# Regrouped expert batches, an earlier and shorter softmax-shift path in attention, and a deeper load pipeline in the expert phase

A Trainium2 kernel in Tile, reviewed for correctness before it was run.

## The reference

~~~python
import numpy as np
import jax
import jax.numpy as jnp
def _softmax(x, axis=-1):
    return jax.nn.softmax(x, axis=axis)
def _gelu(x):
    return jax.nn.gelu(x, approximate=True)
def _silu(x):
    return jax.nn.silu(x)
def _sigmoid(x):
    return jax.nn.sigmoid(x)
def _layernorm(x, axis=-1, eps=1e-05):
    m = jnp.mean(x, axis=axis, keepdims=True)
    v = jnp.var(x, axis=axis, keepdims=True)
    return (x - m) / jnp.sqrt(v + eps)
def _scatter_add(tgt, idx, src, axis=0):
    return tgt.at[idx].add(src)
def _segment_sum(src, seg, n):
    return jax.ops.segment_sum(src, seg, n)
kernel_name = 'mk_adaln_d1_jaxref_r8_812131'
def setup_inputs(seed: int=0):
    np.random.seed(seed)
    _w = jnp.asarray
    def _L0_attn_setup():
        import jax, jax.numpy as jnp
        import numpy as np
        DIM = 128
        HEADS = 16
        HEAD_DIM = DIM // HEADS
        def apply_rope(x):
            B, S, H, D = x.shape
            half = D // 2
            freqs = 1.0 / 10000.0 ** (jnp.arange(half, dtype=jnp.float32) / half)
            pos = jnp.arange(S, dtype=jnp.float32)
            angles = pos[:, None] * freqs[None, :]
            sin = jnp.sin(angles)[None, :, None, :]
            cos = jnp.cos(angles)[None, :, None, :]
            x1, x2 = (x[..., :half], x[..., half:])
            return jnp.concatenate([x1 * cos - x2 * sin, x1 * sin + x2 * cos], axis=-1)
        key = jax.random.key(seed)
        ks = jax.random.split(key, 5)
        x = jax.random.normal(ks[0], (2, 256, DIM), dtype=jnp.float32)
        s = 1.0 / np.sqrt(DIM)
        qkv_w = jax.random.uniform(ks[1], (3 * DIM, DIM), minval=-s, maxval=s, dtype=jnp.float32)
        qkv_b = jax.random.uniform(ks[2], (3 * DIM,), minval=-s, maxval=s, dtype=jnp.float32)
        proj_w = jax.random.uniform(ks[3], (DIM, DIM), minval=-s, maxval=s, dtype=jnp.float32)
        proj_b = jax.random.uniform(ks[4], (DIM,), minval=-s, maxval=s, dtype=jnp.float32)
        return {'x': x, 'qkv_w': qkv_w, 'qkv_b': qkv_b, 'proj_w': proj_w, 'proj_b': proj_b}
    _L0_attn_in = _L0_attn_setup()
    def _L0_ffn_setup():
        import jax, jax.numpy as jnp
        import numpy as np
        NUM_EXPERTS = 160
        TOP_K = 8
        ROUTED_SCALE = 2.5
        HIDDEN = 128
        INTER = 64
        key = jax.random.key(seed)
        ks = jax.random.split(key, 7)
        B, S = (1, 256)
        return {'hidden_states': jax.random.normal(ks[0], (B, S, HIDDEN), dtype=jnp.float32), 'router_w': jax.random.normal(ks[1], (NUM_EXPERTS, HIDDEN), dtype=jnp.float32) * 0.02, 'expert_bias': jnp.zeros((NUM_EXPERTS,), dtype=jnp.float32), 'w_gate': jax.random.normal(ks[2], (NUM_EXPERTS, INTER, HIDDEN), dtype=jnp.float32) * 0.02, 'w_down': jax.random.normal(ks[3], (NUM_EXPERTS, HIDDEN, INTER), dtype=jnp.float32) * 0.02, 'w_gate_shared': jax.random.normal(ks[4], (INTER, HIDDEN), dtype=jnp.float32) * 0.02, 'w_down_shared': jax.random.normal(ks[5], (HIDDEN, INTER), dtype=jnp.float32) * 0.02}
    _L0_ffn_in = _L0_ffn_setup()
    _L0_c = _w((lambda *s: np.random.randn(*s).astype(np.float32) * 0.05)(16, 128))
    _L0_wmod = _w((lambda *s: np.random.randn(*s).astype(np.float32) * 0.05)(128, 6 * 128) * 128 ** (-0.5))
    _d = {'L0_attn_x': _L0_attn_in['x'], 'L0_attn_qkv_w': _L0_attn_in['qkv_w'], 'L0_attn_qkv_b': _L0_attn_in['qkv_b'], 'L0_attn_proj_w': _L0_attn_in['proj_w'], 'L0_attn_proj_b': _L0_attn_in['proj_b'], 'L0_ffn_router_w': _L0_ffn_in['router_w'], 'L0_ffn_expert_bias': _L0_ffn_in['expert_bias'], 'L0_ffn_w_gate': _L0_ffn_in['w_gate'], 'L0_ffn_w_down': _L0_ffn_in['w_down'], 'L0_ffn_w_gate_shared': _L0_ffn_in['w_gate_shared'], 'L0_ffn_w_down_shared': _L0_ffn_in['w_down_shared'], 'L0_c': _L0_c, 'L0_wmod': _L0_wmod}
    _x0 = _d['L0_attn_x']
    _d['L0_attn_x'] = jax.random.normal(jax.random.fold_in(jax.random.key(seed), 1), (16, 512, 128), dtype=_x0.dtype)
    del _x0
    return _d
def reference(L0_attn_x, L0_attn_qkv_w, L0_attn_qkv_b, L0_attn_proj_w, L0_attn_proj_b, L0_ffn_router_w, L0_ffn_expert_bias, L0_ffn_w_gate, L0_ffn_w_down, L0_ffn_w_gate_shared, L0_ffn_w_down_shared, L0_c, L0_wmod):
    def _L0_attn_ref(x, qkv_w, qkv_b, proj_w, proj_b):
        import jax, jax.numpy as jnp
        import numpy as np
        DIM = 128
        HEADS = 16
        HEAD_DIM = DIM // HEADS
        def apply_rope(x):
            B, S, H, D = x.shape
            half = D // 2
            freqs = 1.0 / 10000.0 ** (jnp.arange(half, dtype=jnp.float32) / half)
            pos = jnp.arange(S, dtype=jnp.float32)
            angles = pos[:, None] * freqs[None, :]
            sin = jnp.sin(angles)[None, :, None, :]
            cos = jnp.cos(angles)[None, :, None, :]
            x1, x2 = (x[..., :half], x[..., half:])
            return jnp.concatenate([x1 * cos - x2 * sin, x1 * sin + x2 * cos], axis=-1)
        B, S, D = x.shape
        qkv = x @ qkv_w.T + qkv_b
        q, k, v = jnp.split(qkv, 3, axis=-1)
        q = q.reshape(B, S, HEADS, HEAD_DIM)
        k = k.reshape(B, S, HEADS, HEAD_DIM)
        v = v.reshape(B, S, HEADS, HEAD_DIM)
        q = apply_rope(q)
        k = apply_rope(k)
        scale = 1.0 / np.sqrt(HEAD_DIM)
        attn = jnp.einsum('bqhd,bkhd->bhqk', q, k) * scale
        mask = jnp.triu(jnp.ones((S, S), dtype=bool), k=1)
        attn = jnp.where(mask[None, None], -1000000000.0, attn)
        attn = jax.nn.softmax(attn, axis=-1)
        out = jnp.einsum('bhqk,bkhd->bqhd', attn, v).reshape(B, S, D)
        return out @ proj_w.T + proj_b
    def _L0_ffn_ref(hidden_states, router_w, expert_bias, w_gate, w_down, w_gate_shared, w_down_shared):
        import jax, jax.numpy as jnp
        import numpy as np
        NUM_EXPERTS = 160
        TOP_K = 8
        ROUTED_SCALE = 2.5
        HIDDEN = 128
        INTER = 64
        B, S, H = hidden_states.shape
        x = hidden_states.reshape(-1, H)
        T = x.shape[0]
        logits = x @ router_w.T + expert_bias[None, :]
        probs = jax.nn.sigmoid(logits)
        top_w, top_idx = jax.lax.top_k(probs, TOP_K)
        top_w = top_w / (jnp.sum(top_w, axis=-1, keepdims=True) + 1e-09)
        top_w = top_w * ROUTED_SCALE
        combine = jnp.zeros((T, NUM_EXPERTS), dtype=x.dtype)
        combine = combine.at[jnp.arange(T)[:, None], top_idx].set(top_w)
        h1 = jax.nn.silu(jnp.einsum('th,eih->eti', x, w_gate))
        h1w = h1 * combine.T[:, :, None]
        routed = jnp.einsum('eti,ehi->th', h1w, w_down)
        shared = jax.nn.silu(x @ w_gate_shared.T) @ w_down_shared.T
        return (routed + shared).reshape(B, S, H)
    x = L0_attn_x
    mod = (_silu(L0_c) @ L0_wmod).reshape(L0_c.shape[0], 6, 1, -1)
    sa, ca, ga, sb, cb, gb = (mod[:, 0], mod[:, 1], mod[:, 2], mod[:, 3], mod[:, 4], mod[:, 5])
    ga = (2 * (ga >= 0) - 1) * jnp.maximum(jnp.abs(ga), 0.25)
    gb = (2 * (gb >= 0) - 1) * jnp.maximum(jnp.abs(gb), 0.25)
    h = _layernorm(x, axis=-1) * (1 + ca) + sa
    x = x + ga * _L0_attn_ref(h, L0_attn_qkv_w, L0_attn_qkv_b, L0_attn_proj_w, L0_attn_proj_b)
    h = _layernorm(x, axis=-1) * (1 + cb) + sb
    x = x + gb * _L0_ffn_ref(h, L0_ffn_router_w, L0_ffn_expert_bias, L0_ffn_w_gate, L0_ffn_w_down, L0_ffn_w_gate_shared, L0_ffn_w_down_shared)
    return x
_drawn_inputs = setup_inputs
def setup_inputs(seed=0):
    import zlib
    import numpy as np
    out = dict(_drawn_inputs(seed))
    spreads = {'L0_ffn_expert_bias': (0.0, 0.8)}
    factors = {'L0_attn_qkv_w': 5.559,
     'L0_attn_qkv_b': 6.662,
     'L0_attn_proj_w': 4.401,
     'L0_attn_proj_b': 4.331,
     'L0_ffn_router_w': 8.0,
     'L0_ffn_w_gate': 8.0,
     'L0_ffn_w_down': 8.0,
     'L0_ffn_w_gate_shared': 8.0,
     'L0_ffn_w_down_shared': 8.0,
     'L0_c': 3.022,
     'L0_wmod': 2.897}
    for name, (base, spread) in spreads.items():
        noise = np.random.default_rng([zlib.crc32(name.encode()), seed]).standard_normal(out[name].shape)
        drawn = base * np.exp(spread * noise) if base else spread * noise
        out[name] = jnp.asarray(drawn.astype(out[name].dtype))
    for name, factor in factors.items():
        out[name] = (out[name] * factor).astype(out[name].dtype)
    return out
~~~

## The kernel before

This version passed the check below.

Parts that the change does not touch are left out, as marked.

~~~python
from contextlib import ExitStack
from collections import deque
from types import SimpleNamespace
import concourse.bass as bass
import concourse.tile as tile
from concourse import mybir
from concourse._compat import with_exitstack
FP = mybir.dt.float32
BF = mybir.dt.bfloat16
I32 = mybir.dt.int32
AF = mybir.ActivationFunctionType
ALU = mybir.AluOpType
AX = mybir.AxisListType
PSUM = bass.MemoryType.PSUM
SA, CA, GA, SB, CB, GB = range(6)
NB = 16
S = 512
D = 128
P = 128
NBLK = S // P
H = 16
HD = 8
HP = 32
GH = P // HP
NG = H // GH
NREP = 4
MROW = 96
VW = 168
E = 160
I = 64
NC = E * I // P
GROUPS = (7, 7, 2)
TOPK = 8
FAR = 1e30
TINY = 1e-30
LAG = 5
PACE, PACE_SLOTS = 1.55, 0.7
AFTER, LATER, AHEAD, SLACK = 0.8, 4.0, 3.0, 3.0
URGENT = 3
EPS = 1e-5
TOPK_EPS = 1e-9
ROUTED = 2.5
SCALE = HD ** -0.5
def slot_blocks(batches):
    return TOPK * NBLK * batches + NC
NKM = slot_blocks(max(GROUPS))
def heads_of(v):
    return v[:, :, 0 : H * (HD + 1)].rearrange("p n (h e) -> p n h e", e=HD + 1)
@with_exitstack
def block_kernel(ctx: ExitStack, tc: tile.TileContext, t: dict, out: bass.AP):
    nc = tc.nc
    PE, SP = mybir.EngineType.PE, mybir.EngineType.SP
    ctx.enter_context(
        tc.manual_schedule(engines={PE, SP, mybir.EngineType.Activation, mybir.EngineType.DVE})
    )
    const = ctx.enter_context(tc.tile_pool(name="const", bufs=1))
    sb = ctx.enter_context(tc.tile_pool(name="sb", bufs=1))
    now = SimpleNamespace(ps=None, pairs=3)
    steps = Steps()
    vec, act = Counted(nc.vector, steps, "vec"), Counted(nc.scalar, steps, "act")
    def load(name, shape, dt=FP, rows=False, pool=const):
        dst = pool.tile(shape, dt, tag=name, name=name)
        nc.sync.dma_start(out=dst, in_=t[name].partition_broadcast(P) if rows else t[name])
        return dst
    def mm(out_, lhsT, rhs, start=True, stop=True, share=1):
        steps.last = nc.tensor.matmul(out_, lhsT=lhsT, rhs=rhs, start=start, stop=stop).ins
        n = 1
        for d in rhs.shape[1:]:
            n *= d
        steps.work(max(n, 64) * (4 if rhs.dtype == FP else 1) / share / 2400)
    def turned(out_, in_, ident):
# ... lines 72 to 74 left out
    def fetch_x(b):
        xs[b] = sb.tile([P, NBLK, D], FP, tag="x", name="x", bufs=5)
        nc.sync.dma_start(out=xs[b], in_=t["x"][b].rearrange("(n p) d -> p n d", p=P))
    fetch_x(0)
    with tc.tile_pool(name="pmod", bufs=1, space=PSUM) as pp, tc.tile_pool(
        name="smod", bufs=1
    ) as sp:
        mod = modulation(nc, t, const, pp, sp)
        wproj = load("wprojT", [D, D])
        bv, bproj = load("bv", [D, 1], pool=sp), load("bproj", [D, 1], pool=sp)
        bias_e = load("bias_e", [1, E], pool=sp)
        gated = const.tile([D, NB], FP, tag="gated", name="gated")
        pb_ = pp.tile([D, 1], FP)
# ... lines 88 to 90 left out
        bias3 = const.tile([3, E], BF, tag="bias3", name="bias3")
        three_ = sp.tile([1, 3, E], BF)
# ... lines 93 to 96 left out
        for i in range(3):
            nc.sync.dma_start(out=bias3[i : i + 1, :], in_=three_[:, i, :])
    attn = ExitStack()
    sa = attn.enter_context(tc.tile_pool(name="attn", bufs=1))
    now.ps = attn.enter_context(tc.tile_pool(name="attn_ps", bufs=1, space=PSUM))
    c = SimpleNamespace(
        ident=load("ident", [P, P]),
        wqk=load("wqk", [D, 2, 2, D], pool=sa),
        bqk=load("bqk", [D, 2, 2], pool=sa),
        turn=load("turn", [D, 2, S], pool=sa),
        wv=load("wvT", [D, D], pool=sa),
        identb=load("identb", [P, P], BF),
        mask_q=load("mask_q", [P, 2, P], BF, pool=sa),
        mask_k=load("mask_k", [P, 2, P], BF, pool=sa),
        wproj=wproj,
        onesb=load("onesb", [P, P], BF),
    )
    def load_rest():
        c.wrout = load("wroutT", [D, E])
        c.wgs = load("wgsT", [D, I])
        c.wds = load("wdsT", [I, D])
        c.bias_p = load("bias_p", [NC, 2])
        c.ones = load("ones", [P, 1])
        c.earlier = load("earlier", [P, P], BF)
        c.many = load("many", [1, P], BF)
        c.pairs = load("pairs", [NC, 2, NC])
        c.spread = load("spread", [NC, 2, E])
        c.table = load("table", [P, 2, NKM])
    eps = const.tile([P, 1], FP, tag="eps", name="eps")
    nc.vector.memset(eps, EPS)
    minus = const.tile([P, 1], FP, tag="minus", name="minus")
    nc.vector.memset(minus, -1.0)
    zeros = const.tile([P, 2, D], FP, tag="zeros", name="zeros")
    nc.vector.memset(zeros, 0.0)
    def bank2():
        return now.ps.tile([P, 2, S], FP, tag="s", name="s", bufs=now.pairs)
    def bank(shape=None, dt=FP):
        return now.ps.tile(shape or [P, S], dt, tag="o", name="o", bufs=1)
    stat = const.tile([P, 2, NB * NBLK, 2], FP, tag="stat", name="stat")
    def moments(kind, b, blocks):
        for j in blocks:
            six = sb.tile([P, 6], FP, tag="six", name="six", bufs=2)
            vec.bn_stats(six, xs[b][:, j, :])
            vec.bn_aggr(stat[:, kind, b * NBLK + j, :], six)
    def invert(kind, b):
        s = stat[:, kind, b * NBLK : (b + 1) * NBLK, 1]
        act.activation(s, s, AF.Ln, bias=eps)
        act.activation(s, s, AF.Exp, scale=-0.5)
    def offsets(kind, b):
        m = stat[:, kind, b * NBLK : (b + 1) * NBLK, 0]
        s = stat[:, kind, b * NBLK : (b + 1) * NBLK, 1]
        vec.scalar_tensor_tensor(m, m, -1.0, s, ALU.mult, ALU.mult)
    def normalize(y, kind, b):
        for j in range(NBLK):
            n = b * NBLK + j
            act.activation(
                y[:, j, :],
                xs[b][:, j, :],
# ... lines 155 to 158 left out
    NO_SYNC = mybir.DependencyInfo(mybir.DependencyClass.NoSync, mybir.DependencyReason.DATA)
    SYNC = mybir.DependencyInfo(mybir.DependencyClass.Sync, mybir.DependencyReason.DATA)
    fence = const.tile([1, 8], FP, tag="fence", name="fence")
    behind = []
    def in_order(ins):
        if behind:
            tc.add_manual_dep(ins, behind[-1].name, NO_SYNC, reason="order of issue")
        behind.append(ins)
    def paced():
        mark = nc.gpsimd.memset(fence, 0.0).ins
        if steps.last is not None:
            tc.add_manual_dep(mark, steps.last.name, SYNC, reason="pace")
        in_order(mark)
    def side(op, *args):
        in_order(getattr(nc.gpsimd, op)(*args).ins)
        return LATER
    reps = []
    for i in range(NREP):
        pair = [
            sa.tile([P, GH, S], BF, tag=f"{side_}rep{i}", name=f"{side_}rep{i}") for side_ in "qk"
        ]
        for rep in pair:
            (in_order(nc.gpsimd.memset(rep, 0.0).ins) if i else nc.vector.memset(rep, 0.0))
        ones_ = pair[1][MROW : MROW + 3]
        (in_order(nc.gpsimd.memset(ones_, 1.0).ins) if i else nc.vector.memset(ones_, 1.0))
        reps.append(pair)
    vs = [sa.tile([P, NBLK, VW], FP, tag=f"v{i}", name=f"v{i}") for i in range(3)]
    for v in vs:
        in_order(nc.gpsimd.memset(v, 0.0).ins)
        in_order(nc.gpsimd.memset(heads_of(v)[:, :, :, HD : HD + 1], 1.0).ins)
    parts = [tc.dram_tile([2, NG, 3 * HD, GH * S], BF, name=f"parts{i}") for i in range(3)]
    done = {}
    def prepare(b):
# ... lines 192 to 198 left out
        xn = sa.tile([P, NBLK, D], FP, tag="xn", name="xn")
# ... lines 200 to 204 left out
        hT = sa.tile([D, S], FP, tag="hT", name="hT")
        act.activation(
            hT, pt, AF.Identity, bias=mod[:, SA, b : b + 1], scale=mod[:, CA, b : b + 1]
        )
        for work in (rotate(b, 0, hT), rotate(b, 1, hT), values(b, hT)):
            steps.add(3, work, AFTER)
        yield
    def rotate(b, side_, hT):
        pq = bank2()
        rot = sa.tile([P, 2, S], FP, tag="rot", name="rot", bufs=2)
# ... lines 215 to 228 left out
        three = sa.tile([P, 3, S], BF, tag="three", name="three", bufs=2)
        act.copy(three[:, 0, :], r)
        yield
        yield side("tensor_tensor", r, r, three[:, 0, :], ALU.subtract)
        act.copy(three[:, 1, :], r)
        yield
        yield side("tensor_tensor", three[:, 2, :], r, three[:, 1, :], ALU.subtract)
        to = parts[b % 3]
        for i in range(3):
            if side_ == 0:
                out_ = to[0].rearrange("g (d i) t -> (g d) i t", i=3)[:, i, :]
            else:
                out_ = to[1][:, HD * i : HD * (i + 1), :]
            nc.sync.dma_start(out=out_, in_=three[:, i, :])
        done[b] = done.get(b, 0) + 1
    def values(b, hT):
        pv = bank2()[:, 0, :].rearrange("p (j d) -> p j d", d=D)
        for j in range(NBLK):
            mm(pv[:, j, :], hT[:, j * P : (j + 1) * P], c.wv)
        act.copy(
            heads_of(vs[b % 3])[:, :, :, 0:HD], pv.rearrange("p j (h d) -> p j h d", d=HD)
        )
        done[b] = done.get(b, 0) + 1
        yield
    def fetch(gg):
        b, g = divmod(gg, NG)
        q, k = (rep[0 : 9 * HD].rearrange("r h t -> r (h t)") for rep in reps[gg % NREP])
        of = parts[b % 3]
        nc.sync.dma_start(out=k, in_=of[1, g].unsqueeze(1).broadcast_to([3 * HD, 3, GH * S]))
        for j in range(3):
            nc.sync.dma_start(out=q[3 * HD * j : 3 * HD * (j + 1)], in_=of[0, g])
    def scores(gg, heads, spans, keys):
        q, k = reps[gg % NREP]
        s = bank2().rearrange("p a t -> p (a t)").rearrange("p (h t) -> p h t", h=len(heads))
        n_bank = len(heads) // 2
        for a, h in enumerate(heads):
            for m, (i, c0) in enumerate(spans):
                first = m == 0 and a % n_bank == 0
                blk = slice(i * P, (i + 1) * P)
                if keys:
                    mm(s[:, a, c0 : c0 + S - P * i], k[:, h, blk], q[:, h, i * P : S], first, False)
                else:
                    n = P * (i + 1)
                    mm(
                        s[:, a, c0 : c0 + n], q[0:MROW, h, blk], k[0:MROW, h, 0:n], first, False
                    )
        mask = c.mask_k if keys else c.mask_q
        for a in range(2):
            if len(heads) == 4:
                c0 = 0 if keys else P
                mm(s[:, 2 * a : 2 * a + 2, c0 : c0 + P], c.identb, mask, False, True)
            elif len(spans) == 2:
                c0 = 0 if keys else 2 * P
                to = s[:, a, c0 : c0 + 2 * P].rearrange("p (n t) -> p n t", n=2)
                mm(to, c.identb, mask, False, True)
            else:
                c0 = 0 if keys else S - P
                mm(s[:, a, c0 : c0 + P], c.identb, mask[:, 0, :], False, True)
        return s
    mins = {}
    def maxima(gg, heads, spans):
        if gg not in mins:
            mins[gg] = sa.tile([P, NBLK, GH], FP, tag="mins", name="mins", bufs=3)
        s = scores(gg, heads, spans, False)
        for i, c0 in spans:
            vec.tensor_reduce(
                mins[gg][:, i, heads.start : heads.stop],
                s[:, :, c0 : c0 + P * (i + 1)],
                AX.X,
                ALU.max,
                negate=True,
            )
    MAXIMA = (
        (range(0, 2), ((3, 0),)),
        (range(2, 4), ((3, 0),)),
        (range(0, 2), ((2, 0), (0, 3 * P))),
        (range(2, 4), ((2, 0), (0, 3 * P))),
        (range(0, 4), ((1, 0),)),
    )
    def shift(gg):
        m = mins.pop(gg)
        ms = sa.tile([P, NBLK, 3, GH], BF, tag="ms", name="ms", bufs=2)
        act.copy(ms[:, :, 0, :], m)
        yield
        vec.tensor_tensor(m, m, ms[:, :, 0, :], ALU.subtract)
        act.copy(ms[:, :, 1, :], m)
        yield
        vec.tensor_tensor(ms[:, :, 2, :], m, ms[:, :, 1, :], ALU.subtract)
        yield "o"
        pm = bank([3 * GH, S], BF)
        for j in range(NBLK):
            turned(pm[:, j * P : (j + 1) * P], ms[:, j].rearrange("p i h -> p (i h)"), c.identb)
        mT = sa.tile([3 * GH, S], BF, tag="mT", name="mT", bufs=2)
        act.copy(mT, pm)
        q = reps[gg % NREP][0]
        for i in range(3):
            nc.sync.dma_start(out=q[MROW + i : MROW + i + 1], in_=mT[GH * i : GH * (i + 1), :])
        shifted.add(gg)
    shifted = set()
    WEIGHTS = {0: (0, 0), 3: (1, 0), 1: (1, P), 2: (2, 0)}
    EXPS = (
        (range(0, 2), ((0, 0),)),
        (range(2, 4), ((0, 0),)),
        (range(0, 2), ((3, 0), (1, P))),
        (range(2, 4), ((3, 0), (1, P))),
        (range(0, 4), ((2, 0),)),
    )
    pts = [
        sa.tile([P, GH, n], FP, tag=f"pT{i}", name=f"pT{i}") for i, n in enumerate((S, S, 2 * P))
    ]
    def exponentials(gg, heads, spans):
        s = scores(gg, heads, spans, True)
        pT = pts[WEIGHTS[spans[0][0]][0]]
        act.activation(pT[:, heads.start : heads.stop, :], s, AF.Exp, scale=SCALE)
    def weighted(gg, i, av):
        b, g = divmod(gg, NG)
        which, c0 = WEIGHTS[i]
        for r in range(GH):
            at = (GH * g + r) * (HD + 1)
            mm(
                av[HP * r : HP * (r + 1), i * P : S],
                vs[b % 3][:, i, at : at + HP],
                pts[which][:, r, c0 : c0 + S - P * i],
                i == 0,
                i == 2,
                share=GH,
            )
    def collect(g, avs, att):
        pt = bank()
        for j in range(NBLK):
            turned(pt[:, j * P : (j + 1) * P], avs[:, j * P : (j + 1) * P], c.ident)
        wide_ = pt.rearrange("p (j h d) -> p j h d", j=NBLK, d=HP)
        rs = sb.tile([P, NBLK, GH], FP, tag="rs", name="rs")
        vec.reciprocal(rs, wide_[:, :, :, HD])
        n = HD * GH
        vec.tensor_tensor(
            att[:, :, g * n : (g + 1) * n].rearrange("p j (h d) -> p j h d", d=HD),
            wide_[:, :, :, 0:HD],
            rs.unsqueeze(3).broadcast_to([P, NBLK, GH, HD]),
            ALU.mult,
        )
    def project(b, att):
# ... lines 371 to 373 left out
        aT = sb.tile([D, S], FP, tag="gT", name="aT")
        act.copy(aT, pt)
        yield
        py = bank2()[:, 0, :]
        mm(py, c.wproj, aT)
        yT = sb.tile([D, S], FP, tag="gT", name="yT")
        act.activation(
            yT, py, AF.Identity, bias=gated[:, b : b + 1], scale=mod[:, GA, b : b + 1]
        )
# ... lines 383 to 386 left out
        vec.tensor_tensor(xs[b], xs[b], pt.rearrange("p (j d) -> p j d", d=D), ALU.add)
        nc.sync.dma_start(out=rest[b], in_=xs[b])
    rest = [tc.dram_tile([P, NBLK, D], FP, name=f"rest{b}") for b in range(NB)]
    rows = [tc.dram_tile([P, NBLK, D], FP, name=f"rows{b}") for b in range(NB)]
    class Group:
        def __init__(self, g):
            self.g, self.size, self.first = g, GROUPS[g], sum(GROUPS[:g])
            self.tb = NBLK * self.size
            self.nk = slot_blocks(self.size)
            self.nq = self.nk // 4
            self.scale = sb.tile([P, self.tb], FP, tag=f"scale{g}", name="scale")
            self.idx = sb.tile([P, self.tb, TOPK], I32, tag=f"idx{g}", name="idx")
            self.shift = sb.tile([P, self.nk, 2], FP, tag=f"shift{g}", name="shift")
            self.pid = sb.tile([1, self.nq, 9], I32, tag=f"pid{g}", name="pid")
# ... lines 401 to 403 left out
        def clear(self, k):
            view = self.xg.rearrange("(p n) d -> p n d", p=P)[:, k : k + 4, :]
            nc.sync.dma_start(
                out=view.rearrange("p (a n) d -> p a n d", a=2),
                in_=zeros.unsqueeze(1).broadcast_to([P, 2, 2, D]),
            )
    def route(gr, i):
        b = gr.first + i
        for j in range(0, NBLK, 2):
            moments(1, b, (j, j + 1))
# ... lines 414 to 418 left out
        row = sb.tile([P, 2, D], FP, tag="row", name="row")
        act.copy(row, pr)
        yield
        offsets(1, b)
        yield
        h = sb.tile([P, NBLK, D], FP, tag="h", name="h")
# ... lines 425 to 429 left out
        yield side("tensor_tensor", h, h, row[:, 0:1, :].broadcast_to(full), ALU.add) + 1.5
        nc.sync.dma_start(out=rows[b], in_=h)
        pt = bank2()[:, 0, :]
        for j in range(NBLK):
            turned(pt[:, j * P : (j + 1) * P], h[:, j, :], c.ident)
        hT = sb.tile([D, S], FP, tag="hT2", name="hT2")
        act.copy(hT, pt)
        yield
        pl = bank2()[:, :, 0 : 2 * E]
# ... lines 439 to 442 left out
        key = sb.tile([P, NBLK, E], FP, tag="prob", name="prob")
        act.activation(
            key.rearrange("p (a j) e -> p a (j e)", a=2), pl, AF.Exp, scale=-1.0
        )
        act.activation(key, key, AF.Identity, bias=minus, scale=-1.0)
        yield
        top = sb.tile([P, NBLK, TOPK], FP, tag="top", name="top")
# ... lines 450 to 456 left out
        m = sb.tile([P, NBLK, E], BF, tag="m", name="m", bufs=max(GROUPS) + 2)
# ... lines 458 to 460 left out
        before = sb.tile([P, E], BF, tag="before", name="before", bufs=max(GROUPS) + 3)
        if i == 0:
            vec.memset(before, 0.0)
            gr.before.append(before)
            before = sb.tile([P, E], BF, tag="before", name="before", bufs=max(GROUPS) + 3)
        two = sb.tile([P, 2, E], BF, tag="two", name="two")
# ... lines 467 to 477 left out
    def place(gr):
        tmp = lambda shape, dt, tag: sb.tile(shape, dt, tag=tag, name=tag)
# ... lines 480 to 506 left out
        for n, col in enumerate((3, 0)):
            mm(pb, num[:, col : col + 1], c.spread[:, n, :], n == 0, n == 1)
        first = tmp([1, 2, E], I32, "first")
        digits = tmp([1, 2, E], BF, "digits")
        vec.tensor_scalar(first[:, 0, :], pb, 1.0, None, ALU.add)
        vec.tensor_scalar(first[:, 1, :], first[:, 0, :], 255, None, ALU.bitwise_and)
        vec.tensor_scalar(first[:, 0, :], first[:, 0, :], 8, None, ALU.logical_shift_right)
        vec.tensor_copy(digits, first)
        yield "o"
        pair = tmp([NC, 2, NKM], FP, "of")
# ... lines 517 to 534 left out
        for i in range(gr.size):
# ... lines 536 to 539 left out
            for j in range(NBLK):
# ... lines 541 to 543 left out
                for n, (w, r) in enumerate(terms):
                    to = pk[:, j // 2, j % 2 * E : (j % 2 + 1) * E]
                    mm(to, w, r, j % 2 == 0 and n == 0, j % 2 == 1 and n == len(terms) - 1)
            vec.tensor_tensor(
                key.rearrange("p (a j) e -> p a (j e)", a=2),
# ... lines 549 to 566 left out
        yield "o"
        lim = gr.shift[:, :nk, :]
        for a in range(2):
            pl = bank([P, nk])
# ... lines 571 to 582 left out
    def look_ahead():
        if scatters:
            gr, i = scatters.popleft()
            h = sb.tile([P, NBLK, D], FP, tag="hs", name="hs", bufs=2)
            nc.sync.dma_start(out=h, in_=rows[gr.first + i])
            next_rows.append((gr, i, h))
    def scattering():
        while True:
# ... lines 591 to 595 left out
            for j in range(NBLK):
                for k in range(TOPK):
                    paced()
                    s = nc.gpsimd.indirect_dma_start(
                        out=gr.xg,
                        out_offset=bass.IndirectOffsetOnAxis(
                            ap=gr.idx[:, NBLK * i + j, k : k + 1], axis=0
                        ),
                        in_=h[:, j, :],
                        in_offset=None,
                    ).ins
                    tc.declare_no_dep(s, group=f"scatter{gr.g}", reason="every slot once")
                    tc.add_to_no_dep_group(f"scatter{gr.g}", s)
                    in_order(s)
                    left[gr.g] -= 1
                    yield s
    left = [GROUPS[g] * NBLK * TOPK for g in range(len(GROUPS))]
    moe = SimpleNamespace(sb=None)
    class Quad:
        def __init__(self, gr, q):
            self.gr, self.q = gr, q
            self.rows = slice(4 * q * P, 4 * (q + 1) * P)
        def numbers(self, engine, at, n, top):
            return nc.values_load_multi_w_load_instructions(
                self.gr.pid[0:1, self.q, at : at + n],
                engines=[engine],
                min_val=0,
                max_val=top,
                skip_runtime_bounds_check_because="it counts pairs, and is clipped",
            )[1]
        def load(self):
            self.xs = moe.sb.tile([P, 4, D], FP, tag="xs", name="xs", bufs=4)
            nc.sync.dma_start(
                out=self.xs, in_=self.gr.xg[self.rows, :].rearrange("(p n) d -> p n d", n=4)
            )
            (p0,) = self.numbers(SP, 0, 1, NC - 4)
            self.wd = moe.sb.tile([P, 4, D], FP, tag="wd", name="wd", bufs=7)
            nc.sync.dma_start(out=self.wd, in_=t["wdT"][:, bass.ds(p0, 4), :])
        def turn(self):
            self.pids = self.numbers(PE, 1, 4, NC - 1)
            pt = now.ps.tile([P, S], FP, tag="turn", name="turn")
            for j in range(4):
                turned(pt[:, j * P : (j + 1) * P], self.xs[:, j, :], c.ident)
            self.xT = moe.sb.tile([P, S], FP, tag="xT", name="xT", bufs=2)
            act.copy(self.xT, pt)
        def up(self):
            self.pu = bank2().rearrange("p a (j n) -> p (a j) n", j=2)
            for j in range(4):
                mm(
                    self.pu[:, j, 0 : P + 2],
                    self.xT[:, j * P : (j + 1) * P],
                    wg[:, bass.ds(self.pids[j], 1), :].rearrange("p o n -> p (o n)"),
                )
            z = moe.sb.tile([P, 4, 2], FP, tag="z", name="z", bufs=2)
            self.zi = moe.sb.tile([P, 4, 2], FP, tag="zi", name="zi", bufs=3)
            zp = self.pu[:, :, P : P + 2]
            vec.tensor_tensor(z, zp, self.gr.shift[:, 4 * self.q : 4 * self.q + 4, :], ALU.add)
            vec.tensor_scalar(self.zi, z, 0.0, TINY, ALU.is_equal, ALU.mult)
            vec.tensor_tensor(zp, z, self.zi, ALU.add)
            vec.reciprocal(self.zi, zp)
            self.u = moe.sb.tile([P, 4, P + 2], FP, tag="su", name="su", bufs=3)
            act.activation(self.u, self.pu[:, :, 0 : P + 2], AF.Silu)
        def weigh(self):
            vec.tensor_tensor(self.zi, self.zi, self.u[:, :, P : P + 2], ALU.mult)
            hw = self.u[:, :, 0:P].rearrange("p n (a i) -> p n a i", a=2)
            vec.tensor_tensor(
                hw, hw, self.zi.unsqueeze(3).broadcast_to([P, 4, 2, I]), ALU.mult
            )
        def back(self):
            self.at = self.numbers(PE, 5, 4, 3)
            pt = now.ps.tile([P, S], FP, tag="back", name="back")
            for j in range(4):
                turned(pt[:, j * P : (j + 1) * P], self.u[:, j, 0:P], c.ident)
            self.hT = moe.sb.tile([P, S], FP, tag="hwT", name="hwT", bufs=2)
            act.copy(self.hT, pt)
        def down(self):
            py = now.ps.tile([P, S], FP, tag="down", name="down")
            for j in range(4):
                mm(
                    py[:, j * D : (j + 1) * D],
                    self.hT[:, j * P : (j + 1) * P],
                    self.wd[:, bass.ds(self.at[j], 1), :].rearrange("p o n -> p (o n)"),
                )
            y = moe.sb.tile([P, 4, D], FP, tag="y", name="y", bufs=3)
            nc.scalar.copy(y.rearrange("p n d -> p (n d)"), py)
            nc.sync.dma_start(
                out=self.gr.yg[self.rows, :].rearrange("(p n) d -> p n d", n=4), in_=y
            )
    residual = {}
    def shared_expert(b):
        xr = moe.sb.tile([P, NBLK, D], FP, tag="xr", name="xr", bufs=4)
        nc.sync.dma_start(out=xr, in_=rest[b])
        h = moe.sb.tile([P, NBLK, D], FP, tag="hr", name="hr")
        nc.sync.dma_start(out=h, in_=rows[b])
        yield "o"
        pg = bank([P, D])
        mm(pg, mod[:, GB, b : b + 1].broadcast_to([D, P]), c.ident)
        gate = moe.sb.tile([P, D], FP, tag="gate", name="gate", bufs=4)
        act.copy(gate, pg)
        yield "o"
        pt = bank()
        for j in range(NBLK):
            turned(pt[:, j * P : (j + 1) * P], h[:, j, :], c.ident)
        hT = moe.sb.tile([D, S], FP, tag="hrT", name="hrT")
        act.copy(hT, pt)
        wdg = moe.sb.tile([I, D], FP, tag="wdg", name="wdg")
        vec.tensor_tensor(wdg, c.wds, gate[0:I, :], ALU.mult)
# ... lines 703 to 705 left out
        us = moe.sb.tile([I, S], FP, tag="us", name="us")
        act.activation(us, ph, AF.Silu)
        yield "o"
        py = bank([P, NBLK, D])
# ... lines 710 to 714 left out
    def gathering():
        while True:
# ... lines 717 to 719 left out
            got = moe.sb.tile([P, TOPK, D], FP, tag="got", name="got", bufs=LAG + 2)
# ... lines 721 to 733 left out
    def combine(gr, i, j, got):
        b = gr.first + i
        xr, gate = residual[b]
        for n in (4, 2, 1):
# ... lines 738 to 747 left out
        if j == NBLK - 1:
            nc.sync.dma_start(out=out[b].rearrange("(n p) d -> p n d", p=P), in_=xr)
    NGG = NB * NG
    groups = [Group(g) for g in range(len(GROUPS))]
    clears = deque((gr, k) for gr in groups for k in range(0, gr.nk, 4))
    wg = const.tile([D, NC, P + 2], FP, tag="wg", name="wg")
# ... lines 754 to 765 left out
    def collecting(gg, avs):
        b, g = divmod(gg, NG)
        if g == 0:
            atts[b] = sb.tile([P, NBLK, D], FP, tag="att", name="att")
        collect(g, avs, atts[b])
        collected.add(gg)
        if g == NG - 1:
            steps.add(2, projecting(b), AFTER)
        yield
    def projecting(b):
        yield from project(b, atts.pop(b))
        (gr,) = (gr for gr in groups if gr.first <= b < gr.first + gr.size)
        steps.add(4, routing(gr, b - gr.first), AFTER)
    def routing(gr, i):
        yield from route(gr, i)
        if i == gr.size - 1:
            steps.add(5, placing(gr), AFTER, "o")
    def placing(gr):
        while gr.g and gr.g - 1 not in placed:
            yield "o"
        yield from place(gr)
        placed.add(gr.g)
    def need(there):
        while not there():
            if not steps.tick():
                steps.skip()
    class Behind:
        gg = av = None
    behind_ = Behind()
    def late(i):
        gg, av = behind_.gg, behind_.av
        if gg is None:
            return
        weighted(gg, i, av)
        if i == 2:
            need(lambda: gg == 0 or gg - 1 in collected)
            avs = sb.tile([P, S], FP, tag="avs", name="avs")
            act.copy(avs, av)
            steps.add(1, collecting(gg, avs), steps.behind() + AFTER, "o")
    def attend(gg, pacer):
        def e(n):
            return lambda: exponentials(gg, *EXPS[n])
        def m(n):
            return lambda: gg + 2 < NGG and maxima(gg + 2, *MAXIMA[n])
        def w(i):
            return lambda: late(i)
        def first():
            behind_.gg, behind_.av = gg, now.ps.tile([P, S], FP, tag="av", name="av")
            weighted(gg, 0, behind_.av)
        order = (e(0), m(0), w(1), e(1), m(1), w(3), e(2), m(2), w(2), e(3), m(3), e(4), first, m(4))
        need(lambda: gg in shifted)
        for n, item in enumerate(order):
            item()
            if n % 5 == 2 and clears:
                gr, k = clears.popleft()
                gr.clear(k)
            steps.tick()
            pacer()
        if gg + NREP < NGG:
            need(lambda: done.get((gg + NREP) // NG) == 3)
            fetch(gg + NREP)
    nc.scalar.preload_act_table_set("natural_log_exp_and_others")
    fetch_x(1)
    fetch_x(2)
    load_rest()
    steps.add(3, prepare(0))
    need(lambda: done.get(0) == 3)
    fetch(0)
    fetch(1)
    steps.add(3, prepare(1))
    for gg in range(2):
        for heads, spans in MAXIMA:
            maxima(gg, heads, spans)
            steps.tick()
        if gg == 0:
            steps.add(0, shift(0))
            fetch(2)
            fetch(3)
    need(lambda: done.get(1) == 3)
    pacer = Pacer(PACE, scatter)
    for gg in range(NGG):
        b, g = divmod(gg, NG)
        if g == 0 and b + 2 < NB:
            steps.add(3, prepare(b + 2))
        if g == 2 and b + 3 < NB:
            need(lambda: b < 2 or b - 2 not in xs)
            fetch_x(b + 3)
        if gg + 1 < NGG:
            steps.add(0, shift(gg + 1), AFTER)
        attend(gg, pacer)
        k = (gg - 41) // 2
        if gg % 2 and 0 <= k < 8:
            sl = slice(k * NC // 8, (k + 1) * NC // 8)
            nc.sync.dma_start(out=wg[:, sl, :], in_=t["wgT"][:, sl, :])
    for i in (1, 3, 2):
        late(i)
        steps.tick()
    attn.close()
    moe.sb = ctx.enter_context(tc.tile_pool(name="moe", bufs=1))
    now.ps = ctx.enter_context(tc.tile_pool(name="moe_ps", bufs=1, space=PSUM))
    now.pairs = 2
    gather = gathering()
    pacer = Pacer(PACE_SLOTS, scatter, gather)
    quads = [Quad(gr, q) for gr in groups for q in range(gr.nq)]
    shares = deque((gr.first + i) for gr in groups for i in range(gr.size))
    shared_last, gathered_last = None, -1
    def prepare_sums():
        nonlocal shared_last, gathered_last
        if gathers:
            gathered_last = gathers[0][0].first + gathers[0][1]
        if shares and shares[0] <= gathered_last + 1 and (
            shared_last is None or shared_last in residual
        ):
            shared_last = shares.popleft()
            steps.add(1, shared_expert(shared_last))
    def add_up(most):
        while len(sums) > most:
            b = sums[0][0].first + sums[0][1]
            while b not in residual:
                prepare_sums()
                if not steps.tick():
                    steps.skip()
            combine(*sums.popleft())
    for i in range(-2, len(quads) + 5):
        for stage, q in (
            ("load", i + 2),
            ("turn", i),
            ("weigh", i - 2),
            ("up", i - 1),
            ("back", i - 3),
            ("down", i - 4),
        ):
            if not 0 <= q < len(quads):
                continue
            quad = quads[q]
            if stage == "load" and quad.q == 0:
                need(lambda: quad.gr.g in placed)
                while left[quad.gr.g]:
                    stream(scatter)
            getattr(quad, stage)()
            if stage == "down" and quad.q == quad.gr.nq - 1:
                gathers.extend((quad.gr, k, j) for k in range(quad.gr.size) for j in range(NBLK))
        prepare_sums()
        steps.tick()
        pacer()
        add_up(LAG)
    while stream(gather) is not None:
        steps.tick()
        add_up(2)
        prepare_sums()
    add_up(0)
class Counted:
    def __init__(self, engine, steps, name):
        self.engine, self.steps, self.name = engine, steps, name
        self.rate, self.fixed = (960, 0.15) if name == "vec" else (1200, 0.22)
    def __getattr__(self, op):
        def call(*args, **kwargs):
            n = 1
            for a in (*args, *kwargs.values()):
                k = 1
# ... lines 926 to 932 left out
class Steps:
    def __init__(self):
        self.now = self.free = 0.0
        self.ends = {"vec": 0.0, "act": 0.0}
        self.all, self.last = [], None
    def work(self, us):
        self.now = max(self.now + us, *(e - AHEAD for e in self.ends.values()))
    def follow(self, name, us):
        self.ends[name] = max(self.ends[name], self.now + 0.3) + us
    def behind(self):
        return max(0.0, max(self.ends.values()) - self.now)
    def add(self, rank, steps, delay=0.0, kind=None):
        self.all.append([rank, self.now + delay, kind, steps])
        self.all.sort(key=lambda s: s[0])
    def tick(self, most=2):
        ran = 0
        for s in list(self.all):
            if ran == most:
                break
            if s[1] > self.now or (s[2] == "o" and self.free > self.now):
                continue
            if s[0] > URGENT and self.behind() > SLACK and self.now - s[1] < 2 * AHEAD:
                continue
            what = next(s[3], self)
            after = self.now + self.behind()
            if s[2] == "o":
                self.free = after + 0.3
            if what is self:
                self.all.remove(s)
            else:
                s[1] = after + (what if isinstance(what, float) else AFTER)
                s[2] = what if what == "o" else None
            ran += 1
# ... lines 966 to 970 left out
def modulation(nc, t, const, pp, sp):
    cT = sp.tile([D, NB], FP, name="cT")
    wmod = sp.tile([D, 6 * D], FP, name="wmod")
    nc.sync.dma_start(out=cT, in_=t["cT"])
    nc.sync.dma_start(out=wmod, in_=t["wmod"])
    mod = const.tile([D, 6, NB], FP, tag="mod", name="mod")
    sc = sp.tile([D, NB], FP)
    nc.scalar.activation(sc, cT, AF.Silu)
    pm = pp.tile([D, 6, NB], FP)
# ... lines 980 to 986 left out
    for k in (GA, GB):
        g = mod[:, k, :]
        sign = sp.tile([D, NB], FP)
        nc.vector.tensor_scalar(sign, g, 0.0, 2.0, ALU.is_ge, ALU.mult)
        nc.vector.tensor_scalar(sign, sign, 1.0, None, ALU.subtract)
        mag = sp.tile([D, NB], FP)
# ... lines 993 to 997 left out
_OUT = (NB, S, D)
def _dims():
    import numpy as np
    return np.tile(np.repeat(np.arange(HD), GH), NG)
def _constants():
# ... lines 1003 to 1021 left out
    return {
# ... lines 1023 to 1033 left out
        "table": np.stack(
            [np.tile(block, (P, 1)), slot[:, None] + P * block[None, :]], 1
# ... lines 1036 to 1041 left out
def kernel(**inputs):
# ... lines 1043 to 1045 left out
    a = {k.removeprefix("L0_"): np.asarray(v) for k, v in inputs.items()}
    order = np.arange(D).reshape(NG, GH, HD).transpose(0, 2, 1).reshape(D)
    both = np.stack([order, order ^ (HD // 2)])
    wqk = a["attn_qkv_w"][: 2 * D].reshape(2, D, D)[:, both]
    bqk = a["attn_qkv_b"][: 2 * D].reshape(2, D)[:, both]
# ... lines 1051 to 1077 left out
    for name, v in arrays.items():
        v = np.ascontiguousarray(v)
        given[f"in_{name}"] = v
        aps[name] = nc.dram_tensor(
            f"in_{name}", v.shape, mybir.dt.from_np(v.dtype), kind="ExternalInput"
        ).ap()
    out = nc.dram_tensor("out", _OUT, FP, kind="ExternalOutput").ap()
# ... lines 1085 to 1089 left out
~~~

## The change

The change splits the sixteen batches into four expert groups of 6, 5, 3 and 2, so that placing and scattering begin sooner and less remains after attention. The row-maximum shift is split into bf16 parts wholly on the Vector engine, written into the query rows by one DMA, and started as soon as the maxima for two groups ahead are complete. The order of scores, maxima and weighted sums inside `attend` is rearranged to match. Expert quads are loaded three trips ahead instead of two, with one more weight buffer, and the pacing constants are tightened.

~~~diff
--- before.py
+++ after.py
@@ -28,14 +28,14 @@
 VW = 168
 E = 160
 I = 64
 NC = E * I // P
-GROUPS = (7, 7, 2)
+GROUPS = (6, 5, 3, 2)
 TOPK = 8
 FAR = 1e30
 TINY = 1e-30
 LAG = 5
-PACE, PACE_SLOTS = 1.55, 0.7
+PACE, PACE_SLOTS = 1.3, 0.6
 AFTER, LATER, AHEAD, SLACK = 0.8, 4.0, 3.0, 3.0
 URGENT = 3
 EPS = 1e-5
 TOPK_EPS = 1e-9
@@ -307,23 +307,19 @@
     )
     def shift(gg):
         m = mins.pop(gg)
         ms = sa.tile([P, NBLK, 3, GH], BF, tag="ms", name="ms", bufs=2)
-        act.copy(ms[:, :, 0, :], m)
-        yield
+        vec.tensor_copy(ms[:, :, 0, :], m)
         vec.tensor_tensor(m, m, ms[:, :, 0, :], ALU.subtract)
-        act.copy(ms[:, :, 1, :], m)
-        yield
+        vec.tensor_copy(ms[:, :, 1, :], m)
         vec.tensor_tensor(ms[:, :, 2, :], m, ms[:, :, 1, :], ALU.subtract)
         yield "o"
         pm = bank([3 * GH, S], BF)
         for j in range(NBLK):
             turned(pm[:, j * P : (j + 1) * P], ms[:, j].rearrange("p i h -> p (i h)"), c.identb)
         mT = sa.tile([3 * GH, S], BF, tag="mT", name="mT", bufs=2)
         act.copy(mT, pm)
-        q = reps[gg % NREP][0]
-        for i in range(3):
-            nc.sync.dma_start(out=q[MROW + i : MROW + i + 1], in_=mT[GH * i : GH * (i + 1), :])
+        nc.sync.dma_start(out=reps[gg % NREP][0][MROW : MROW + 3], in_=mT)
         shifted.add(gg)
     shifted = set()
     WEIGHTS = {0: (0, 0), 3: (1, 0), 1: (1, P), 2: (2, 0)}
     EXPS = (
@@ -628,9 +624,9 @@
             nc.sync.dma_start(
                 out=self.xs, in_=self.gr.xg[self.rows, :].rearrange("(p n) d -> p n d", n=4)
             )
             (p0,) = self.numbers(SP, 0, 1, NC - 4)
-            self.wd = moe.sb.tile([P, 4, D], FP, tag="wd", name="wd", bufs=7)
+            self.wd = moe.sb.tile([P, 4, D], FP, tag="wd", name="wd", bufs=8)
             nc.sync.dma_start(out=self.wd, in_=t["wdT"][:, bass.ds(p0, 4), :])
         def turn(self):
             self.pids = self.numbers(PE, 1, 4, NC - 1)
             pt = now.ps.tile([P, S], FP, tag="turn", name="turn")
@@ -806,17 +802,22 @@
         def e(n):
             return lambda: exponentials(gg, *EXPS[n])
         def m(n):
             return lambda: gg + 2 < NGG and maxima(gg + 2, *MAXIMA[n])
+        def shift_next():
+            if gg + 2 < NGG:
+                steps.add(0, shift(gg + 2), steps.behind())
         def w(i):
             return lambda: late(i)
         def first():
             behind_.gg, behind_.av = gg, now.ps.tile([P, S], FP, tag="av", name="av")
             weighted(gg, 0, behind_.av)
-        order = (e(0), m(0), w(1), e(1), m(1), w(3), e(2), m(2), w(2), e(3), m(3), e(4), first, m(4))
+        order = (m(0), e(0), m(1), e(1), w(1), m(2), w(3), e(2), m(3), w(2), m(4), e(3), e(4), first)
         need(lambda: gg in shifted)
         for n, item in enumerate(order):
             item()
+            if n == 10:
+                shift_next()
             if n % 5 == 2 and clears:
                 gr, k = clears.popleft()
                 gr.clear(k)
             steps.tick()
@@ -836,10 +837,10 @@
     for gg in range(2):
         for heads, spans in MAXIMA:
             maxima(gg, heads, spans)
             steps.tick()
+        steps.add(0, shift(gg), steps.behind())
         if gg == 0:
-            steps.add(0, shift(0))
             fetch(2)
             fetch(3)
     need(lambda: done.get(1) == 3)
     pacer = Pacer(PACE, scatter)
@@ -849,10 +850,8 @@
             steps.add(3, prepare(b + 2))
         if g == 2 and b + 3 < NB:
             need(lambda: b < 2 or b - 2 not in xs)
             fetch_x(b + 3)
-        if gg + 1 < NGG:
-            steps.add(0, shift(gg + 1), AFTER)
         attend(gg, pacer)
         k = (gg - 41) // 2
         if gg % 2 and 0 <= k < 8:
             sl = slice(k * NC // 8, (k + 1) * NC // 8)
@@ -885,11 +884,11 @@
                 prepare_sums()
                 if not steps.tick():
                     steps.skip()
             combine(*sums.popleft())
-    for i in range(-2, len(quads) + 5):
+    for i in range(-3, len(quads) + 5):
         for stage, q in (
-            ("load", i + 2),
+            ("load", i + 3),
             ("turn", i),
             ("weigh", i - 2),
             ("up", i - 1),
             ("back", i - 3),
~~~

## The check

The check is the build for the chip, then a run in the instruction-level simulator with its race detector on. The run must end, and the outputs must be finite and agree with the reference within bounds. The ways it can end:

A. it passes
B. a data race: two accesses to the same memory (SBUF, PSUM or DRAM) that nothing orders, a PSUM bank conflict among them
C. a semaphore race: a wait that different increments can meet, or an increment or clear that is not ordered with a wait and can change what the wait sees
D. deadlock or hang: instructions wait on each other for ever, whether the build finds the cycle, the simulator stops, or the run times out
E. NaN or inf turns up in an output or on the way
F. wrong values: finite, but they differ from the reference by more than the check allows
G. a read of memory that was never written or still holds another tile's data, or an access out of bounds
H. the build refuses the kernel: no space, an operand or instruction that the hardware rules do not allow, or a check of the builder such as low-precision accumulation
I. the chip stops the program with an error

## The review, before the run

**Clearing of the slot buffers (least trusted).** Each group's `xg` is a DRAM tile that scatters fill only in part. `Quad.load` then reads every row of it through `self.gr.xg[self.rows, :]`. The padding rows get a value only from `gr.clear(k)`.
- The list is `clears = deque((gr, k) for gr in groups for k in range(0, gr.nk, 4))`, one entry per four blocks.
- With `nk = 32 * size + 80`, the old groups (7, 7, 2) give 304, 304 and 144 blocks, so 76 + 76 + 36 = 188 clears.
- The new groups give 272, 240, 176 and 144 blocks, so 68 + 60 + 44 + 36 = 208 clears.
- The only visible pop is `if n % 5 == 2 and clears:` inside `attend`. `order` still has 14 items, so it fires at n = 2, 7 and 12, three times per call. Over `NGG` = 64 calls that is 192.
- 188 fitted in 192, but 208 does not. Sixteen clears remain, all in the last group.

The code after the attention loop is fully shown, and so is `Quad.load`. Neither drains `clears`. Only left-out lines, such as those in `place` or `scattering`, could.

In the last group, 172 clears go to the earlier groups and 20 of 36 reach it. `clear` uses the view `"(p n) d -> p n d"`, so columns n = 80..143 stay unwritten: 64 × 128 = 8192 of 18432 rows. Scatters fill 2·512·8 = 8192 rows, placed by expert pair with padding, so they do not coincide with that set. Unused blocks at the end and part-filled blocks contain never-written rows, which read as NaN. These go through `turned`, `up`, Silu and `down`. If a PE transpose is evaluated as a product with the identity, a never-written row spreads NaN across its whole block, so real slots could be hit too.

**Clears against scatters.** Group 0 is cleared during gg 22, group 1 during gg 42 and group 2 during gg 57. Their last attention groups are gg 23, 43 and 55. Projection, routing and placing follow those, so a late clear over scattered rows is unlikely, though group 2 has the least margin.

**`mT` to q in one DMA.** The source is [12, 512] with rows ordered (i h), and the destination is [3, 4, 512]. Row-major order agrees with the three old copies. Unequal shapes with equal counts already pass, as in `out=k` ([72, 2048] from [24, 3, 2048]) and in the store of `three`. Safe.

**Shift timing.** `m(4)` is item 10 and `shift_next` runs after it, so all five maxima have been issued. `need(lambda: gg in shifted)` bounds the live shifts to two, matching `ms` and `mT` with bufs=2. `mins` has three. Groups 0 and 1 get their shifts in the prologue, so every gg has one. The target q rows were last read in `attend(gg-2)`, already issued.

**`pts` reuse.** `w(1)` and `w(3)` (items 4 and 6) precede `e(2)` (7). `w(2)` (9) precedes `e(4)` (12). `first` follows `e(0)` and `e(1)`. The `av` accumulation still runs 0, 1, 3, 2. Safe.

**Quad pipeline.** Load q = i+3 is issued before turn q = i, so four `xs` are live against bufs=4. `wd` lives from i+3 to i−4, eight against bufs=8. The released slots' last readers were issued a trip earlier, so there is no cycle.

**Routing buffers.** `m` has 8 slots and `before` 9. Group 0 holds 6 and 7, leaving the same slack of two as before.

**Space.** `wd` adds 2 KiB. `shift` and `pid` together add about 1.4 KiB. `m`, `before`, `table` and `of` together give back about 2.1 KiB. The attention pool is about as large as the expert pool, so overflow is possible but not likely. The PSUM layout is unchanged at eight banks.

**Numerics.** The bf16 split on the Vector engine keeps the same three-part residual scheme. Safe.

The unwritten rows could be reported as an uninitialised read rather than as NaN. A left-out drain would make the version pass.

Chances: A 17%, B 3%, C 1%, D 6%, E 43%, F 4%, G 19%, H 6%, I 1%.

Forecast: E

## The result

The version produced NaN or inf.

~~~text
NonfiniteError: xg3_251 has 5632 nan elements, 8.59375%
~~~

## The repair

A later version passed the same check. Against the failing version:

~~~diff
--- before.py
+++ after.py
@@ -811,19 +811,19 @@
         def first():
             behind_.gg, behind_.av = gg, now.ps.tile([P, S], FP, tag="av", name="av")
             weighted(gg, 0, behind_.av)
         order = (m(0), e(0), m(1), e(1), w(1), m(2), w(3), e(2), m(3), w(2), m(4), e(3), e(4), first)
         need(lambda: gg in shifted)
         for n, item in enumerate(order):
             item()
             if n == 10:
                 shift_next()
-            if n % 5 == 2 and clears:
+            if n % 4 == 1 and clears:
                 gr, k = clears.popleft()
                 gr.clear(k)
             steps.tick()
             pacer()
         if gg + NREP < NGG:
             need(lambda: done.get((gg + NREP) // NG) == 3)
             fetch(gg + NREP)
     nc.scalar.preload_act_table_set("natural_log_exp_and_others")
     fetch_x(1)
~~~

## Why

**The fault.** The padding rows of each group's `xg` get a value only from `gr.clear(k)`, and the new grouping creates more clears than the attention loop pops.

The list is built by `clears = deque((gr, k) for gr in groups for k in range(0, gr.nk, 4))`. A group has `TOPK * NBLK * batches + NC` blocks, which is 32 per batch plus 80. Sixteen batches in G groups therefore need 128 + 20·G clears.
- `GROUPS = (7, 7, 2)` gives 76 + 76 + 36 = 188.
- `GROUPS = (6, 5, 3, 2)` gives 68 + 60 + 44 + 36 = 208.

The pop is `if n % 5 == 2 and clears:` inside `attend`. `order` holds 14 items before and after the change, so the test is true at n = 2, 7 and 12. `NGG` is 64, so at most 192 clears are issued. The old grouping fitted with four to spare. The new one leaves sixteen in the deque.

The deque is in group order, so all sixteen belong to group 3. The first three groups take 172 clears and group 3 gets 20 of its 36. `clear` covers columns n = k to k+3 of the `"(p n) d -> p n d"` view, so columns 80 to 143 of 144 are never cleared. Those are the rows whose number modulo 144 is 80 or more.

**How the message comes about.** Before the first quad of a group is loaded, `while left[quad.gr.g]:` issues the remaining scatters. `Quad.load` then reads 512 whole rows through `self.gr.xg[self.rows, :]`. That is 512 × 128 = 65536 elements, and 5632 of 65536 is the printed 8.59375%. The 5632 elements are 44 whole rows of 128.

Any 512 consecutive rows of group 3 contain between 192 and 256 uncleared rows. Scatters had written all but 44 of them in the reported quad. The 44 held the NaN with which the simulator fills unwritten memory. The name `xg3` and the absence of an earlier report for the other groups match the count.

**The repair.** The only changed line is `if n % 4 == 1 and clears:`. It is true at n = 1, 5, 9 and 13, so four clears go out per call and up to 256 over the loop. The 208 are used up after 52 calls, at gg 51. Every column of every group is then written before any quad is loaded.

This cures the fault, since the missing writes are now made and no check is relaxed. The clears also end earlier than in the failing version: group 2's at gg 42 instead of gg 57, ahead of that group's last attention step, gg 55.

The rest of the change stayed as it was in the version that passed: the Vector-engine split in `shift`, the single DMA of `mT`, the new `order`, `bufs=8` for `wd`, the load three trips ahead and the pacing constants. None of these is the cause.

The repaired budget is still a fixed count: it suffices up to six groups (248), and seven would need 268. Issuing each group's remaining `clears` before that group's first scatter would remove the dependence on the count (not run); a clear issued after the group's scatters could zero real rows.

**Not settled.** The message does not say which quad of group 3 was read. It does not show whether, in the failing version, NaN would have reached `out`, because the run stopped at the first report.

## On a chip

Possibly, depending on what HBM holds in those rows, and nothing shown states that. By the code each slot's arithmetic in `up`, `weigh` and `down` stays in its own row, so finite leftovers whose results do not overflow should stay in padding rows; leftover NaN or inf could reach real slots of the same block through `turned`, since the Trainium skill's page "TensorE: Matmul & The Clock Gate" describes the PE transpose as a product with an identity. No chip run is shown.

## The review in hindsight

The review named the fault and the right letter. The deciding step was to count both sides of one queue: "188 fitted in 192, but 208 does not. Sixteen clears remain, all in the last group." It took the producer from `slot_blocks` and the consumer from the 14 items of `order`, a line the change had rewritten without altering its length or the test on n.

It left two doubts: a drain in left-out lines, and an uninitialised-read report instead of NaN. The run closed both. The review followed the NaN on through `turned`, `up`, Silu and `down`, but the report came at the source: the printed percentage fits the 65536 elements that one `Quad.load` reads from `xg`.

## What to carry to other kernels

When a change alters how work is partitioned, recount every queue that is drained at a fixed cadence elsewhere: entries produced against pops available over the whole loop. A fixed cost per part, here 80 padding blocks per group, makes the total grow with the number of parts even when the payload stays the same. If a buffer is filled only in part by scatters and read whole, show that each remaining row is written before the read. When a tool prints a count and a percentage, divide them: the operand size and the number of bad rows point to the reading instruction.
